# A change to a kernel

A Trainium2 kernel in raw Bass. Each change is traced through the code before it is run; then its result is given, and at the end why.

## The inputs

From the reference program:

~~~python
kernel_name = 'mk_seq_preln_d2_jaxref_r8_1499e8'
~~~

The reference program's inputs, by name, type and shape:

~~~text
L0_attn_hidden_states: float32 [4, 1024, 128]
L0_attn_wq: float32 [128, 128]
L0_attn_bq: float32 [128]
L0_attn_wk: float32 [128, 128]
L0_attn_bk: float32 [128]
L0_attn_wv: float32 [128, 128]
L0_attn_bv: float32 [128]
L0_attn_wo: float32 [128, 128]
L0_attn_bo: float32 [128]
L0_attn_wfq: float32 [128, 128]
L0_attn_bfq: float32 [128]
L0_attn_wfg: float32 [128, 128]
L0_attn_bfg: float32 [128]
L0_attn_up: float32 [16, 1, 8]
L0_attn_uz: float32 [16, 1, 8]
L0_ffn_gate_w: float32 [64, 128]
L0_ffn_gate_b: float32 [64]
L0_ffn_w1: float32 [64, 88, 128]
L0_ffn_w2: float32 [64, 128, 88]
L0_ffn_w3: float32 [64, 88, 128]
L0_ffn_ws1: float32 [176, 128]
L0_ffn_ws2: float32 [128, 176]
L0_ffn_ws3: float32 [176, 128]
L1_attn_ln1_g: float32 [128]
L1_attn_ln1_b: float32 [128]
L1_attn_wq: float32 [128, 128]
L1_attn_wk: float32 [128, 128]
L1_attn_wv: float32 [128, 128]
L1_attn_wo: float32 [128, 128]
L1_attn_bo: float32 [128]
L1_attn_ln2_g: float32 [128]
L1_attn_ln2_b: float32 [128]
L1_attn_w_ff1: float32 [128, 512]
L1_attn_b_ff1: float32 [512]
L1_attn_w_ff2: float32 [512, 128]
L1_attn_b_ff2: float32 [128]
L1_attn_w_d: float32 [128, 128]
L1_attn_b_d: float32 [128]
L1_ffn_router_w: float32 [8, 128]
L1_ffn_gate_w: float32 [8, 128, 256]
L1_ffn_gate_b: float32 [8, 256]
L1_ffn_up_w: float32 [8, 128, 256]
L1_ffn_up_b: float32 [8, 256]
L1_ffn_down_w: float32 [8, 256, 128]
L1_ffn_down_b: float32 [8, 128]
~~~

## The kernel

This version passes the check below. Parts that the changes do not touch are left out, as marked.

~~~python
from contextlib import ExitStack, contextmanager
import concourse.bass as bass
from concourse import mybir
F32 = mybir.dt.float32
F32R = mybir.dt.float32r
BF16 = mybir.dt.bfloat16
I32 = mybir.dt.int32
U32 = mybir.dt.uint32
ALU = mybir.AluOpType
ACT = mybir.ActivationFunctionType
X_AXIS = mybir.AxisListType.X
P = 128
D = 128
B, S = 4, 1024
NT = B * S // P
TB = S // P
H0, DH0 = 16, 8
GH = 4
NG = H0 // GH
R = 32
EPS = 1e-5
START = 1
E1, F1 = 8, 256
LS = 1
TPS = (2 * B * S // LS - E1) // P + E1
SLOT = D + 2
# ... lines 27 to 30 left out
def stand_alone(eng):
    eng.nop(nofuse=True)
class Steps:
    def __init__(self, eng, sem, base=0, alone=False):
        self.eng, self.sem, self.base, self.alone, self.n = eng, sem, base, alone, 0
    def done(self, ins):
        ins.then_inc(self.sem, 1)
        self.n += 1
# ... lines 39 to 42 left out
    def do(self, ins):
        self.done(ins)
        self.settle()
def project_batches(nc, t, sem, ps):
    ctx = ExitStack()
    with ctx:
        def sb(name, shape, dt=F32):
            return ctx.enter_context(nc.sbuf_tensor(name, shape, dt))
# ... lines 51 to 59 left out
        half = sb("half", [P, TB])
        xn = sb("xn", [P, TB, D])
        xT = sb("xT", [P, S])
# ... lines 63 to 68 left out
        g2 = sb("g2", [P, TB, H0])
# ... lines 70 to 72 left out
        loaded, st_own, own, rst, trd, turned, xts, act, pe = (sem("p1_" + n) for n in (
            "loaded", "stat_steps", "dve_steps", "rstd_ready", "xn_ready", "xn_turned", "xn_copied",
            "act_steps", "pe_steps"))
        tok, evac = sem("p1_qkv_ready"), sem("p1_qkv_taken")
        halfs = sem("p1_half_ready")
        block = ctx.enter_context(nc.Block())
        @block.sync
        def _(sp):
            def rows(b, counter):
# ... lines 82 to 99 left out
        STAT_STEPS, DVE_STEPS = TB + 2, 9
# ... lines 101 to 180 left out
        def _(a):
            a.wait_ge(loaded, N_LOADED)
            def turned_rows(b):
                a.wait_ge(turned, b + 1)
                a.activation(xT[:], t["tp"][:], ACT.Copy).then_inc(xts, 1)
# ... lines 186 to 206 left out
        def _(e):
            e.wait_ge(loaded, N_LOADED)
            def turn(b):
                e.wait_ge(trd, b + 1)
                for i in range(TB):
                    last = e.transpose(t["tp"][:, i * P:(i + 1) * P], xn[:, i, :], t["ident"][:])
                last.then_inc(turned, 1)
# ... lines 214 to 281 left out
class Ring:
    BANKS = 3
    def __init__(self, events, after=None, b=None):
        self.events, self.after = sorted(events, key=lambda x: x[0]), after
# ... lines 286 to 297 left out
    def bank(self, n):
        return (self.at + n) % self.BANKS
    def full(self, n):
# ... lines 301 to 303 left out
    def before(self, n):
# ... lines 305 to 308 left out
def attend(nc, t, sem, ps):
    ctx = ExitStack()
    with ctx:
        def sb(name, shape, dt=F32):
            return ctx.enter_context(nc.sbuf_tensor(name, shape, dt))
# ... lines 314 to 337 left out
        block = ctx.enter_context(nc.Block())
# ... lines 339 to 392 left out
        def _(sp):
            for s in t["spent1"]:
                sp.sem_clear(s)
            rows = t["ybuf"].rearrange("(p n) d -> p (n d)", p=P)
# ... lines 397 to 420 left out
        def _(pool):
            def build(b, u):
                v = b * NG + u
                s = Steps(pool, pool_own, v * POOL_STEPS, alone=True)
                s.settle()
                pool.wait_ge(qk_copied, v * 4)
                stand_alone(pool)
                build_rows(pool, t, bass.ds(b * TB, TB), u, s)
            for u in range(1, NG):
                build(0, u)
            with pool.Fori(1, B) as b:
                for u in range(NG):
                    pool.wait_ge(pv_done, (b * NG + u - NG + 1) * STEPS)
                    build(b, u)
        @block.tensor
        def _(e):
            def event(b, ring, n):
# ... lines 438 to 440 left out
                bank = tp[ring.bank(n)]
# ... lines 442 to 445 left out
                else:
                    _, was, w, half = ring.events[m]
# ... lines 448 to 478 left out
            def score_step(b, n, first):
                g, hf, kt, pair = n // 32, n // 16 % 2, n // 2 % 8, n % 2
# ... lines 481 to 530 left out
        def _(a):
            def operands(b, ring, n):
                _, kind, u, c = ring.events[n]
                bank = tp[ring.bank(n)]
# ... lines 535 to 539 left out
                else:
                    dst = {"Q": qT, "K": kT}[kind][u % NG]
# ... lines 542 to 566 left out
        def _(dve):
# ... lines 568 to 576 left out
            def event(b, ring, n):
                _, kind, u, at = ring.events[n]
                bank = tp[ring.bank(n)]
# ... lines 580 to 590 left out
                elif kind == "X":
                    dve.wait_ge(tp_full, ring.full(n))
                    h, i, c = at
                    dve.reduce_max(mx[:, h, i, c:c + 1], bank[:], X_AXIS).then_inc(tp_free, 1)
                    if at == LAST_ROWS:
                        row_maxima(b, u, ring, n)
            def body(b, first, last):
                ring = ring_of(b, first, last)
                for n in range(len(ring.events)):
                    event(b, ring, n)
# ... lines 601 to 605 left out
E0, K0, CAP, I0 = 64, 6, 64, 88
SI = 2 * I0
ROW = 2 * D
N_TOK = B * S
# ... lines 610 to 618 left out
        last = dve.tensor_scalar(out[:, k, :], src[:, tile, :], mv[:, 0, bass.ds(tile, 1)],
                                 mv[:, 1, bass.ds(tile, 1)], ALU.subtract, ALU.mult)
# ... lines 621 to 627 left out
    s.do(dve.scalar_tensor_tensor(out=tmp[:, 0, :], in0=tmp[:, 0, :], scalar=0.25, in1=tmp[:, 0, :],
                                  op0=ALU.mult, op1=ALU.mult))
    s.do(dve.tensor_tensor(mv[:, 1, :], tmp[:, 0, :], tmp[:, 1, :], ALU.add))
STATS_STEPS = 7
def output_projection(nc, t, sem, ps):
    ctx = ExitStack()
    with ctx:
        def sb(name, shape, dt=F32):
            return ctx.enter_context(nc.sbuf_tensor(name, shape, dt))
# ... lines 637 to 641 left out
        loaded, biased, taken, turned, turned_sb, proj, added, own, varr = (sem("p3_" + n) for n in (
            "loaded", "x_biased", "ctx_taken", "turned", "turned_copied", "projected", "added",
            "dve_steps", "var_ready"))
        block = ctx.enter_context(nc.Block())
        @block.sync
        def _(sp):
            for s in t["spent2"]:
                sp.sem_clear(s)
            for counter in (turned, added):
                sp.sem_inc(counter, START)
            sp.dma_start(wo[:], t["wo"]).then_inc(loaded, 16)
            sp.dma_start(bo[:], t["bo"].partition_broadcast(P)).then_inc(loaded, 16)
            load_weights(sp, t["w4"])
        @block.gpsimd
        def _(pool):
            pool.wait_ge(loaded, 32)
            with pool.Fori(0, NC) as c:
                pool.tensor_tensor(X[:, bass.ds(c * CH, CH), :], X[:, bass.ds(c * CH, CH), :],
                                   bo[:].unsqueeze(1).broadcast_to([P, CH, D]), ALU.add).then_inc(biased, 1)
            pool.wait_ge(own, STATS_STEPS)
            pool.tensor_tensor(mv[:, 1, :], mv[:, 1, :], t["neg_half"][:, 0:NT], ALU.pow).then_inc(varr, 1)
            pool.wait_ge(varr, 1)
        @block.scalar
        def _(a):
            def take(c, i):
                a.activation(ctile[:, i, :, :], att[:, bass.ds(c * CH, CH), :], ACT.Copy).then_inc(taken, 1)
            def body(c, i, first, last):
                if not last:
                    a.wait_ge(turned, START + c)
                    take(c + 1, 1 - i)
                a.wait_ge(turned, START + c + 1)
                a.activation(cT[:, i, :], ps[i][:], ACT.Copy).then_inc(turned_sb, 1)
            take(0, 0)
            chunks(a, body)
        @block.tensor
        def _(e):
            e.wait_ge(loaded, 32)
            def turn(c, i):
                e.wait_ge(taken, c + 1)
                for k in range(CH):
                    last = e.transpose(ps[i][:, k * P:(k + 1) * P], ctile[:, i, k, :], t["ident"][:])
                last.then_inc(turned, 1)
            def body(c, i, first, last_chunk):
                if not last_chunk:
                    turn(c + 1, 1 - i)
                e.wait_ge(turned_sb, c + 1)
                if not first:
                    e.wait_ge(added, START + c - 1)
                for k in range(CH):
                    last = e.matmul(ps[2 + i][:, k * D:(k + 1) * D], cT[:, i, k * P:(k + 1) * P], wo[:],
                                    start=True, stop=True)
                last.then_inc(proj, 1)
            turn(0, 0)
            chunks(e, body)
        @block.vector
        def _(dve):
# ... lines 698 to 700 left out
            def body(c, i, first, last):
                dve.wait_ge(proj, c + 1)
                dve.wait_ge(biased, c + 1)
                xc = X[:, bass.ds(c * CH, CH), :]
                dve.tensor_tensor(xc, xc, ps[2 + i][:].rearrange("p (k d) -> p k d", k=CH),
                                  ALU.add).then_inc(added, 1)
                if not first:
                    dve.wait_ge(added, START + c)
                    statistics(c - 1)
            chunks(dve, body)
            dve.wait_ge(added, START + NC)
# ... lines 712 to 714 left out
def load_weights(sp, w):
    for dst, src in w["transfers"]:
        sp.dma_start(dst, src).then_inc(w["loaded"], 16)
# ... lines 718 to 725 left out
def gate_and_shared(nc, t, sem, ps):
    ctx = ExitStack()
    with ctx:
        def sb(name, shape, dt=F32):
            return ctx.enter_context(nc.sbuf_tensor(name, shape, dt))
# ... lines 731 to 741 left out
        silu = sb("silu", [I0, 2 * CH * P])
        hid = sb("hid", [I0, 2, 2 * CH * P])
        X, mv, keys = t["X"], t["mv"], t["keys"]
        (pool_own, norm, turned, turned_sb, up, sil, hrd, down, gat, ex, own, kt, stored, ysum) = (
            sem("p4_" + n) for n in ("pool_steps", "x_normed", "turned", "turned_copied", "up_done", "silu_done",
                                     "hidden_ready", "down_done", "gate_done", "exp_done", "dve_steps",
                                     "keys_turned", "rows_stored", "z_added"))
        block = ctx.enter_context(nc.Block())
        rows = t["rows"].rearrange("(c k p) r -> c p k r", k=CH, p=P)
        DVE_STEPS, POOL_CHUNK = 6 + 3 * CH, 3
        FIRST = 1
        @block.sync
        def _(sp):
            for counter in (stored, hrd, ysum, kt, t["keys_in"]):
                sp.sem_inc(counter, START)
            with sp.Fori(0, NC // 2) as c2:
                for i in range(2):
                    c = 2 * c2 + i
                    sp.wait_ge(own, FIRST + (c + 1) * DVE_STEPS)
                    sp.dma_start(rows[c], xrow[:, i, :, :]).then_inc(stored, 16)
            sp.wait_ge(stored, START + 16 * NC)
        @block.gpsimd
        def _(pool):
# ... lines 765 to 767 left out
            def body(c, i, first, last):
                s = Steps(pool, pool_own, c * POOL_CHUNK, alone=True)
                score = xrow[:, i, :, D:D + E0]
                pool.wait_ge(own, FIRST + c * DVE_STEPS + 4)
                stand_alone(pool)
                s.do(pool.tensor_tensor(score, score, bc(den[:, i, :]), ALU.mult))
                s.do(pool.tensor_tensor(sel[:], score, gb[:].unsqueeze(1).broadcast_to([P, CH, E0]),
                                        ALU.add))
                pool.wait_ge(own, FIRST + c * DVE_STEPS + 6 + 2 * CH)
                stand_alone(pool)
                if not first:
                    pool.wait_ge(kt, START + c)
                    stand_alone(pool)
                s.do(pool.tensor_tensor(keyrow[:], mask[:], bc(tokv[:, bass.ds(c * CH, CH)]), ALU.mult))
                assert s.n == POOL_CHUNK
            chunks(pool, body)
        @block.scalar
        def _(a):
            def exponentials(c, i):
                a.wait_ge(own, FIRST + c * DVE_STEPS + 2)
                a.activation(xrow[:, i, :, D:D + E0], sc[:], ACT.Exp).then_inc(ex, 1)
            def body(c, i, first, last):
                a.wait_ge(up, c + 1)
                a.wait_ge(hrd, START + c)
                a.activation(silu[:], t["bank23"][0:I0, :], ACT.Silu).then_inc(sil, 1)
                if not last:
                    exponentials(c + 1, 1 - i)
            exponentials(0, 0)
            chunks(a, body)
        @block.tensor
        def _(e):
            e.wait_ge(loaded, LOADED)
            def turn(c, i):
                e.wait_ge(norm, c + 1)
                for k in range(CH):
                    last = e.transpose(ps[0][:, k * P:(k + 1) * P], xrow[:, i, k, 0:D], t["ident"][:])
                last.then_inc(turned, 1)
            def gate(c, i, first=False):
                e.wait_ge(turned_sb, c + 1)
                if not first:
                    e.wait_ge(own, FIRST + (c - 1) * DVE_STEPS + 2)
# ... lines 809 to 813 left out
            def turn_keys(c):
                e.wait_ge(pool_own, (c + 1) * POOL_CHUNK)
                e.wait_ge(t["keys_in"], START + c)
# ... lines 817 to 820 left out
            def down_rows(c, i):
                e.wait_ge(hrd, START + c + 1)
                e.wait_ge(ysum, START + c)
                for k in range(CH):
                    for f in range(2):
                        last = e.matmul(ps[6][:, k * D:(k + 1) * D],
                                        hid[:, i, f * CH * P + k * P:f * CH * P + (k + 1) * P],
                                        ws2[:, f, :], start=(f == 0), stop=(f == 1))
                last.then_inc(down, 1)
            def body(c, i, first, last_chunk):
                e.wait_ge(turned_sb, c + 1)
                e.wait_ge(hrd, START + c)
# ... lines 833 to 836 left out
                last.then_inc(up, 1)
# ... lines 838 to 851 left out
        def _(dve):
# ... lines 853 to 857 left out
            def turned_rows(c, i):
                dve.wait_ge(turned, c + 1)
                dve.tensor_copy(xnT[:, i, :], ps[0][:]).then_inc(turned_sb, 1)
# ... lines 861 to 888 left out
            def ranks(c, i):
                s = Steps(dve, own, FIRST + c * DVE_STEPS + 6 + 2 * CH, alone=True)
                s.settle()
                for k in range(CH):
                    s.done(dve.tensor_tensor_scan(xrow[:, i, k, D + E0:ROW], mask[:, k, :], zero[:],
                                                  0.0, ALU.add, ALU.add))
                assert 6 + 2 * CH + s.n == DVE_STEPS
            def hidden(c, i):
                dve.wait_ge(sil, c + 1)
                dve.tensor_tensor(hid[:, i, :], silu[:], t["bank45"][0:I0, :], ALU.mult).then_inc(hrd, 1)
            def finish(c):
                dve.wait_ge(kt, START + c + 1)
                dve.tensor_copy(keys[:, bass.ds(c * CH * P, CH * P)], ps[7][0:E0, :])\
                    .then_inc(t["keys_in"], 1)
                dve.wait_ge(down, c + 1)
                xc = X[:, bass.ds(c * CH, CH), :]
                dve.tensor_tensor(xc, xc, ps[6][:].rearrange("p (k d) -> p k d", k=CH),
                                  ALU.add).then_inc(ysum, 1)
            def body(c, i, first, last):
                sums(c, i)
                if not last:
                    if not first:
                        dve.wait_ge(stored, START + 16 * c)
                    normalise(c + 1, 1 - i)
                picks(c, i)
                if not last:
                    turned_rows(c + 1, 1 - i)
# ... lines 916 to 926 left out
            turned_rows(0, 0)
            logits(0, 0)
            chunks(dve, body)
            dve.wait_ge(t["keys_in"], START + NC)
def pick_slots(nc, t, sem, ps):
    ctx = ExitStack()
    with ctx:
        def sb(name, shape, dt=F32):
            return ctx.enter_context(nc.sbuf_tensor(name, shape, dt))
        half = N_TOK // 2
        fold = sb("fold", [P, half])
        work = sb("work", [P, half])
        first = sb("firstk", [P, CAP])
        both = sb("bothk", [E0, 2 * CAP])
        both2 = sb("bothk2", [E0, 2 * CAP])
        found = sb("found", [E0, CAP])
# ... lines 943 to 948 stand in the diff
            s.done(dve.tensor_copy(fold[0:E0, :], keys[:, 0:half]))
            s.do(dve.tensor_copy(fold[E0:P, :], keys[:, half:N_TOK]))
            def largest(out, a, b):
                for r in range(CAP // 8):
                    s.do(dve.max(out[:, r * 8:(r + 1) * 8], a[:]))
                    s.do(dve.match_replace(b[:], out[:, r * 8:(r + 1) * 8], a[:], 0.0))
                    a, b = b, a
            largest(first, fold, work)
            s.done(dve.tensor_copy(both[:, 0:CAP], first[0:E0, :]))
            s.do(dve.tensor_copy(both[:, CAP:2 * CAP], first[E0:P, :]))
            largest(found, both, both2)
            dve.wait_ge(turned, 1)
            v = ps[0][0:CAP, 0:E0].rearrange("p (j o) -> p j o", o=2)
            s.done(dve.tensor_copy(slotv[0:CAP, :], v[:, :, 0]))
            s.do(dve.tensor_copy(slotv[CAP:P, :], v[:, :, 1]))
            s.do(dve.tensor_scalar(t["tok"][:], slotv[:], -1.0, float(N_TOK), ALU.mult, ALU.add))
            s.do(dve.tensor_scalar(t["gidx"][:], t["tok"][:], float(N_TOK - 1), None, ALU.min))
            s.do(dve.tensor_scalar(t["full"][:], slotv[:], 0.0, None, ALU.is_gt))
            t["pick_steps"] = s.n
        @block.tensor
# ... lines 969 to 1150 stand in the diff
def rstd_of(pool, t, own, steps, ready):
    pool.wait_ge(own, steps)
    pool.tensor_tensor(t["mv"][:, 1, :], t["mv"][:, 1, :], t["neg_half"][:, 0:NT], ALU.pow).then_inc(ready, 1)
def expert_weights(nc, t, sb, sem):
    NF = F1 // P
    w = {"raw": sb("gateup7", [P, E1, 2, F1])}
    for n in ("high", "low"):
        w[n] = sb("gateup7" + n, [P, E1 * 2 * F1], F32R)
    w["down"] = sb("down7", [P, E1 * NF * D])
    w["loaded"], w["split_high"], w["split"] = (sem("w7_" + n) for n in ("loaded", "high_parts", "low_parts"))
    def load(sp):
        for i, n in enumerate(("gate_w1", "up_w1")):
            sp.dma_start(w["raw"][:, :, i, :], t[n].rearrange("e d f -> d e f")).then_inc(w["loaded"], 16)
        sp.dma_start(w["down"][:].rearrange("p (m d) -> p m d", d=D),
                     t["down_w1"].rearrange("e (n p) d -> p (e n) d", p=P)).then_inc(w["loaded"], 16)
    def split(pool):
# ... lines 1167 to 1169 left out
        for i in range(2):
            h = slice(i * HALF, (i + 1) * HALF)
            pool.tensor_copy(w["high"][:, h], raw[:, h]).then_inc(w["split_high"], 1)
        pool.wait_ge(w["split_high"], 2)
        for i in range(2):
            h = slice(i * HALF, (i + 1) * HALF)
# ... lines 1176 to 1180 left out
def combine(nc, t, sem, ps):
    ctx = ExitStack()
    with ctx:
        def sb(name, shape, dt=F32):
            return ctx.enter_context(nc.sbuf_tensor(name, shape, dt))
        YB = 4
        yk = sb("yk", [P, YB, CH, K0 * D])
# ... lines 1188 to 1190 left out
        ld = [sem(f"p7_rows_loaded_{i}") for i in range(YB)]
        summed, added, stat, own, var1, nrm = (sem("p7_" + n) for n in (
            "summed", "added", "stats", "dve_steps", "rstd_ready", "normed"))
        block = ctx.enter_context(nc.Block())
        y = t["ybuf"].rearrange("(c k p s) d -> c p k (s d)", k=CH, p=P, s=K0)
        @block.sync
        def _(sp):
            sp.sem_inc(summed, START)
            def load(c, i):
                sp.dma_start(yk[:, i, :, :], y[c]).then_inc(ld[i], 16)
            for c in range(YB):
                load(c, c)
            with sp.Fori(1, NC // YB) as c4:
                for i in range(YB):
                    c = YB * c4 + i
                    sp.wait_ge(summed, START + c - YB + 1)
                    load(c, i)
            load_weights(sp, t["w8"])
            t["w7"]["load"](sp)
        @block.gpsimd
        def _(pool):
            rstd_of(pool, t, own, STATS_STEPS, var1)
            rstd_of(pool, t, own, 2 * STATS_STEPS, var1)
            pool.wait_ge(var1, 2)
        @block.vector
        def _(dve):
# ... lines 1217 to 1219 left out
            def add(c, i, count, first=False):
# ... lines 1221 to 1228 left out
                dve.wait_ge(summed, START + c + 1)
# ... lines 1230 to 1241 left out
            def normalise(c):
                normalise_chunk(dve, XO[:, bass.ds(c * CH, CH), :], X, mv, c).then_inc(nrm, 1)
# ... lines 1244 to 1262 left out
def linear_attention(nc, t, sem, ps):
    ctx = ExitStack()
    with ctx:
        def sb(name, shape, dt=F32):
            return ctx.enter_context(nc.sbuf_tensor(name, shape, dt))
# ... lines 1268 to 1288 left out
        turned, kmm, qvm, q_turned, e_turned, ctx_done, applied, projected = (sem("p8_" + n) for n in (
# ... lines 1290 to 1294 left out
        block = ctx.enter_context(nc.Block())
# ... lines 1296 to 1302 left out
        def _(sp):
            for counter in (k_copied, v_copied, q_copied, added):
                sp.sem_inc(counter, START)
            load_weights(sp, t["w9"])
        @block.gpsimd
        def _(pool):
            t["w7"]["do_split"](pool)
            pool.wait_ge(ld, LOADED)
            with pool.Fori(0, B) as b:
                pool.wait_ge(nrm, (b + 1) * CB)
                xc = XO[:, bass.ds(b * TB, TB), :]
                pool.tensor_tensor(xc, xc, bo[:].unsqueeze(1).broadcast_to([P, TB, D]), ALU.add)\
                    .then_inc(biased, 1)
            rstd_of(pool, t, own2, STATS_STEPS, rst)
            pool.wait_ge(rst, 1)
        @block.tensor
        def _(e):
            e.wait_ge(ld, LOADED)
            def turn(c, i):
                e.wait_ge(nrm, c + 1)
                for k in range(CH):
                    last = e.transpose(ps[0][:, k * P:(k + 1) * P], h[:, i, k, :], t["ident"][:])
                last.then_inc(turned, 1)
            def project(c, i):
                e.wait_ge(h_copied, c + 1)
                e.wait_ge(k_copied, START + c)
                e.matmul(ps[1][:], wk[:], hT[:, i, :], start=True, stop=True).then_inc(kmm, 1)
                e.wait_ge(v_copied, START + c)
# ... lines 1331 to 1334 left out
            def turn_q(c):
                e.wait_ge(q_own, (c + 1) * Q_STEPS)
                e.wait_ge(q_copied, START + c)
# ... lines 1338 to 1341 left out
            def turn_k(b):
                e.wait_ge(k_exp, b + 1)
                e.wait_ge(added, START + b * CB)
# ... lines 1345 to 1355 left out
            def apply(b):
                e.wait_ge(k_own, (b + 1) * K_STEPS)
                e.wait_ge(q_copied, START + (b + 1) * CB)
# ... lines 1359 to 1391 left out
        def _(a):
            a.wait_ge(ld, LOADED)
            def copy_h(c, i):
                a.wait_ge(turned, c + 1)
                a.activation(hT[:, i, :], ps[0][:], ACT.Identity, bias=lncol[:, 1:2],
                             scale=lncol[:, 0:1]).then_inc(h_copied, 1)
            def copy_k(c):
                a.wait_ge(kmm, c + 1)
                a.activation(kT[:, bass.ds(c * W, W)], ps[1][:], ACT.Copy).then_inc(k_copied, 1)
# ... lines 1401 to 1408 left out
            def copy_q(c):
                a.wait_ge(q_turned, c + 1)
                a.activation(qT[:, bass.ds(c * W, W)], ps[4][:], ACT.Copy).then_inc(q_copied, 1)
# ... lines 1412 to 1419 left out
            def copy_applied(b):
                a.wait_ge(applied, b + 1)
                a.activation(aT[:], t["bank67"], ACT.Copy).then_inc(a_copied, 1)
# ... lines 1423 to 1445 left out
        def _(dve):
# ... lines 1447 to 1474 left out
            def maxima_k(b):
                s = Steps(dve, k_own, b * K_STEPS)
                dve.wait_ge(k_copied, START + (b + 1) * CB)
# ... lines 1478 to 1485 left out
            def add(b):
# ... lines 1487 to 1492 left out
                dve.wait_ge(added, START + (b + 1) * CB)
                for k in range(TB):
                    dve.bn_stats(stats[:, b * TB + k, :], XO[:, b * TB + k, :]).then_inc(stat, 1)
            def body(b, first, last):
# ... lines 1497 to 1499 left out
                if not last:
                    dve.wait_ge(turned, b * CB + 1)
# ... lines 1502 to 1543 left out
def feed_and_experts(nc, t, sem, ps):
    ctx = ExitStack()
    with ctx:
        def sb(name, shape, dt=F32):
            return ctx.enter_context(nc.sbuf_tensor(name, shape, dt))
        NF = FF // P
        W = 2 * F1
        RB, XB, YB = 4, 4, 4
        CPS, LIST = NC // LS, N_TOK // LS
        wf1, wf2, wd, lncol, bf1, bf2, bd, ld = (t["w9"][n] for n in ("wf1", "wf2", "wd", "ln", "bf1", "bf2",
                                                                      "bd", "loaded"))
        LOADED = 16 * len(t["w9"]["transfers"])
        rw, before, ones, slot0, tok2, tilenum, fills, biases, ld10 = (t["w10"][n] for n in (
# ... lines 1557 to 1566 left out
        rows = sb("slotrows", [P, RB, CH, SLOT])
# ... lines 1568 to 1583 left out
        xg = sb("xg7", [P, XB, SLOT])
        xh, xl = sb("xh7", [P, 2, P], F32R), sb("xl7", [P, 2, P], F32R)
        sil, hid, hidT = (sb(n, [P, 2, F1]) for n in ("sil7", "hid7", "hidT7"))
        yo, dest = sb("yo7", [P, YB, D]), sb("dest7", [P, 2 * YB], I32)
        nrm, turned, hts, f1, gl, xoturned, xots, d1, xs, stat, own, rst, xb_r = (
# ... lines 1589 to 1602 left out
        xturned, xhs, xls, up, sl, hd, hturned, hTs, dn, yo_r, dest_r = (sem("p11_" + n) for n in (
# ... lines 1604 to 1607 left out
        block = ctx.enter_context(nc.Block())
# ... lines 1609 to 1653 left out
        def _(pool):
# ... lines 1655 to 1668 left out
            def send(c, k):
# ... lines 1670 to 1672 left out
                for a in range(2):
                    pool.indirect_dma_start(
                        out=t["slots"],
                        out_offset=bass.IndirectOffsetOnAxis(ap=slot[:, c * CH + k, a:a + 1], axis=0),
                        in_=rows[:, c % RB, k, :], in_offset=None).then_inc(scat[c % RB], 16)
            def result_out(n):
# ... lines 1679 to 1681 left out
                pool.indirect_dma_start(
                    out=t["ypair"],
                    out_offset=bass.IndirectOffsetOnAxis(ap=dest[:, n % (2 * YB):n % (2 * YB) + 1], axis=0),
                    in_=yo[:, n % YB, :], in_offset=None, bounds_check=2 * N_TOK - 1,
                    oob_is_err=False).then_inc(yout[n % YB], 16)
# ... lines 1687 to 1703 left out
        def _(e):
            e.wait_ge(ld, LOADED)
            def turn(c):
                e.wait_ge(nrm, c + 1)
                if c:
                    e.wait_ge(hts, c)
                for k in range(CH):
                    last = e.transpose(ps[0][:, k * P:(k + 1) * P], h[:, c % 2, k, :], t["ident"][:])
                last.then_inc(turned, 1)
# ... lines 1713 to 1763 left out
            def product(c):
                bank = ps[5 + 2 * (c % 2)]
# ... lines 1766 to 1811 left out
            def turn_tile(n):
                e.wait_ge(xld[n % XB], 16 * (n // XB + 1))
                if n >= 2:
                    e.wait_ge(xls, n - 1)
                e.transpose(ps[n % 2][:, 0:P], xg[:, n % XB, 0:D], t["ident"][:]).then_inc(xturned, 1)
            def gate_up(n):
# ... lines 1818 to 1822 left out
                bank = ps[2 + n % 2][:]
# ... lines 1824 to 1830 left out
                e.matmul(bank, xh[:, n % 2, :], w_low[:, at], start=False, stop=True).then_inc(up, 1)
# ... lines 1832 to 1839 left out
            def down(n):
# ... lines 1841 to 1844 left out
                bank = ps[6 + n % 2][:, 0:D]
# ... lines 1846 to 1868 left out
        def _(a):
            a.wait_ge(ld, LOADED)
            def turned_rows(c):
                a.wait_ge(turned, c + 1)
                if c >= 2:
                    a.wait_ge(f1, (c - 1) * NF)
                a.activation(hT[:, c % 2, :], ps[0][:], ACT.Identity, bias=lncol[:, 1:2],
                             scale=lncol[:, 0:1]).then_inc(hts, 1)
            def turned_sources(c):
# ... lines 1878 to 1880 left out
                a.activation(xoT[:, c % 2, :], ps[6][:], ACT.Copy).then_inc(xots, 1)
# ... lines 1882 to 1888 left out
            def router_rows(c):
# ... lines 1890 to 1892 left out
                a.activation(xfT[:], ps[6][:], ACT.Copy).then_inc(rts, 1)
# ... lines 1894 to 1896 left out
            a.activation(wf2T[:], ps[5][:], ACT.Copy).then_inc(w2ts, 1)
            for c in range(NC + 3):
# ... lines 1899 to 1902 left out
                if c == 0:
                    a.wait_ge(wfdm, 1)
                    a.activation(wfd[:], ps[5][:], ACT.Copy).then_inc(wfd_r, 1)
# ... lines 1906 to 1910 left out
            def high(n):
                a.wait_ge(xturned, n + 1)
                if n >= 2:
                    a.wait_ge(up, n - 1)
                a.activation(xh[:, n % 2, :], ps[n % 2][:, 0:P], ACT.Copy).then_inc(xhs, 1)
            def silu(n):
                a.wait_ge(up, n + 1)
                if n >= 2:
                    a.wait_ge(hd, n - 1)
                a.activation(sil[:, n % 2, :], ps[2 + n % 2][:, 0:F1], ACT.Silu).then_inc(sl, 1)
            def hidden_rows(n):
                a.wait_ge(hturned, n + 1)
                if n >= 2:
                    a.wait_ge(dn, n - 1)
                a.activation(hidT[:, n % 2, :], ps[4 + n % 2][:, 0:F1], ACT.Copy).then_inc(hTs, 1)
# ... lines 1926 to 1935 left out
        def _(dve):
            dve.wait_ge(ld, LOADED)
            dve.tensor_copy(bf2rep[:], bf2[:].broadcast_to([P, P])).then_inc(rep_r, 1)
            def normalise(c):
                if c >= 2:
                    dve.wait_ge(turned, c - 1)
# ... lines 1942 to 2068 left out
            def low(n):
                dve.wait_ge(xhs, n + 1)
                if n >= 2:
                    dve.wait_ge(up, n - 1)
                dve.tensor_tensor(xl[:, n % 2, :], ps[n % 2][:, 0:P], f32(xh[:, n % 2, :]), ALU.subtract)\
                    .then_inc(xls, 1)
                dve.wait_ge(xld[n % XB], 16 * (n // XB + 1))
# ... lines 2076 to 2085 left out
            def result(n):
                dve.wait_ge(dn, n + 1)
                if n >= YB:
                    dve.wait_ge(yout[n % YB], 16 * (n // YB))
                dve.tensor_copy(yo[:, n % YB, :], ps[6 + n % 2][:, 0:D]).then_inc(yo_r, 1)
            def add_pairs(c):
                dve.wait_ge(yld[c % 4], 16 * (c // 4 + 1))
                for a, done in ((0, first_r), (1, both_r)):
                    for k in range(CH):
# ... lines 2095 to 2097 left out
                        dve.scalar_tensor_tensor(out=X[:, tile, :], in0=yk[:, c % 4, k, a * D:(a + 1) * D],
                                                 scalar=pw[:, a, tile:tile + 1], in1=X[:, tile, :],
                                                 op0=ALU.mult, op1=ALU.add).then_inc(done, 1)
# ... lines 2101 to 2113 left out
def network(nc, t):
    with ExitStack() as ctx:
        def sb(name, shape, dt=F32, c=ctx):
            return c.enter_context(nc.sbuf_tensor(name, shape, dt))
        def sem(name):
            return ctx.enter_context(nc.semaphore(name))
# ... lines 2120 to 2128 left out
        ps = [psum[:, i * 512:(i + 1) * 512] for i in range(8)]
# ... lines 2130 to 2133 left out
        ident = sb("ident", [P, P])
# ... lines 2135 to 2140 left out
        with nc.Block() as block:
            @block.sync
            def _(sp):
                sp.dma_start(ident[:], t["ident"]).then_inc(consts, 16)
                sp.wait_ge(consts, 16)
            @block.gpsimd
            def _(pool):
                pool.memset(t["neg_half"][:], -0.5)
        t["ident"] = ident
        t["w4"] = gate_weights(t, sb, sem)
        with ExitStack() as c:
            t["qkv"] = sb("qkv", [P, NT, 3 * D], F32, c)
            t["att"] = t["qkv"][:, :, 0:D]
            with ExitStack() as c2:
                t["gco"] = sb("gco", [P, NT, 2, H0], F32, c2)
                attention_buffers(t, lambda n, shape, dt=F32: sb(n, shape, dt, c2), sem)
                with passing() as (own_sem, t["spent1"]):
                    project_batches(nc, t, own_sem, ps)
                with passing() as (own_sem, t["spent2"]):
                    attend(nc, t, own_sem, ps)
            output_projection(nc, t, sem, ps)
# ... lines 2162 to 2167 stand in the diff
                pick_slots(nc, t, sem, ps)
            routed_experts(nc, t, sem, ps)
        t["XO"] = sb("XO", [P, NT, D])
        t["w7"] = expert_weights(nc, t, sb, sem)
        t["w8"], t["w9"], t["w10"] = (weights(t, sb, sem) for weights in (
            linear_weights, feed_forward_weights, router_weights))
        combine(nc, t, sem, ps)
        linear_attention(nc, t, sem, ps)
        feed_and_experts(nc, t, sem, ps)
def constants(np):
    u = np.arange(S, dtype=np.float64) - S // 2
    u2_low = np.mod(u * u, 128)
    one = np.ones(S)
    krows = np.stack([u * u - u2_low, u2_low, u * u - u2_low, u2_low, u, u, -one, -one], -1)
    part = np.arange(P)
    return {
        "ident": np.eye(P, dtype=np.float32),
# ... lines 2185 to 2187 left out
        "before": np.triu(np.ones((P, P)), 1).astype(np.float32),
        "ones": np.ones((P, P), np.float32),
        "slot0": np.broadcast_to(np.tile(N_TOK // LS * np.arange(E1) + 1, CH), (P, CH * E1)).astype(np.float32),
        "tok2": (2 * (P * np.arange(NT)[None] + part[:, None])).astype(np.float32),
        "tilenum": np.broadcast_to(np.arange(TPS), (P, TPS)).astype(np.float32),
        "fills": np.broadcast_to(P * np.arange(NT), (P, NT)).astype(np.float32),
        "tokv": (N_TOK - P * np.arange(NT)[None] - part[:, None]).astype(np.float32),
    }
def kernel(**inputs):
# ... lines 2197 to 2204 left out
    for n in ("wq", "wk", "wv", "wo", "wfq", "wfg", "bq", "bk", "bv", "bo", "bfq", "bfg", "up", "uz"):
# ... lines 2206 to 2208 left out
    arrays["ws2T"] = f0["ws2"].T.reshape(2, I0, D).transpose(1, 0, 2)
    arrays["w1T"] = f0["w1"].transpose(2, 0, 1).reshape(D, E0 * I0)
    arrays["w3T"] = f0["w3"].transpose(2, 0, 1).reshape(D, E0 * I0)
    arrays["w2T"] = f0["w2"].transpose(2, 0, 1).reshape(I0, E0 * D)
# ... lines 2213 to 2225 left out
    t["rows"] = nc.dram_tensor("token_rows", (N_TOK, ROW), F32, kind="Internal").ap()
    t["ybuf"] = nc.dram_tensor("pick_rows", (N_TOK * K0, D), F32, kind="Internal").ap()
# ... lines 2228 to 2232 left out
~~~

## The check

Each version is built for the chip and then run in the instruction-level simulator with its race detector on. The run must end, and the outputs must be finite and agree with the reference within bounds. A version can fail by a data race, a semaphore race, a deadlock, NaN or inf, wrong values, a read of memory that it has not written, or a refusal by the build. The simulator fills memory that was never written with NaN and refuses most reads of bytes that still belong to an earlier tile.

## Change 1, to the kernel above

~~~diff
--- before.py
+++ after.py
@@ -943,6 +943,11 @@
         keys, slotv = t["keys"], t["slotv"]
         own, turned = sem("p5_dve_steps"), sem("p5_turned")
         block = ctx.enter_context(nc.Block())
+        @block.sync
+        def _(sp):
+            for g in range(WB5):
+                t["w5"]["load_up"](sp, g)
+                t["w5"]["load_down"](sp, g)
         @block.vector
         def _(dve):
             s = Steps(dve, own)
@@ -969,182 +974,171 @@
         def _(e):
             e.wait_ge(own, t["pick_steps"] - 5)
             e.transpose(ps[0][0:CAP, 0:E0], found[:], t["ident"][0:E0, 0:E0]).then_inc(turned, 1)
+GT5 = 4
+EG5 = 2 * GT5
+WB5 = 2
+def pick_weights(t, sb, sem):
+    w = {"up": sb("w1b", [P, WB5, 2, EG5 * I0]), "down": sb("w2b", [I0, WB5, EG5 * D])}
+    w["up_in"], w["down_in"] = ([sem(f"p6_{n}_weights_{i}") for i in range(WB5)] for n in ("up", "down"))
+    def load_up(sp, g):
+        for a, n in enumerate(("w1T", "w3T")):
+            sp.dma_start(w["up"][:, g % WB5, a, :], t[n][:, g * EG5 * I0:(g + 1) * EG5 * I0])\
+                .then_inc(w["up_in"][g % WB5], 16)
+    def load_down(sp, g):
+        sp.dma_start(w["down"][:, g % WB5, :], t["w2T"][:, g * EG5 * D:(g + 1) * EG5 * D])\
+            .then_inc(w["down_in"][g % WB5], 16)
+    w["load_up"], w["load_down"] = load_up, load_down
+    return w
 def routed_experts(nc, t, sem, ps):
     ctx = ExitStack()
     with ctx:
         def sb(name, shape, dt=F32):
             return ctx.enter_context(nc.sbuf_tensor(name, shape, dt))
-        GT = 4
-        NGR = E0 // 2 // GT
-        EG = 2 * GT
-        w1 = sb("w1b", [P, 2, EG * I0])
-        w3 = sb("w3b", [P, 2, EG * I0])
-        w2 = sb("w2b", [I0, 2, EG * D])
-        xg = [sb(f"xg{i}", [P, GT, ROW]) for i in range(2)]
-        sidx = [sb(f"sidx{i}", [P, GT], I32) for i in range(2)]
-        didx = [sb(f"didx{i}", [P, GT], I32) for i in range(2)]
-        yo = [sb(f"yo{i}", [P, GT, D]) for i in range(2)]
-        xT = sb("xgT", [P, GT * P])
-        silu = sb("silu5", [I0, GT * P])
-        hid = sb("hid5", [I0, 2, GT * P])
-        sr = sb("scorerank", [P, 2, GT, 2])
-        dst = sb("dstf", [P, NGR * GT])
-        w13, wd = ([sem(f"p6_{n}_weights_{i}") for i in range(2)] for n in ("up", "down"))
-        (ixr, dxr, gth, turned, turned_sb, up, sil, hrd, down, own, sct, freed, yrd) = (
-            sem("p6_" + n) for n in (
-                "index_ready", "target_ready", "gathered", "turned", "turned_copied", "up_done",
-                "silu_done", "hidden_ready", "down_done", "dve_steps", "scattered", "scatter_over",
-                "y_ready"))
+        GT, EG = GT5, EG5
+        NGR = E0 // EG
+        XB, YB, AHEAD = 4, 4, 3
+        up_w, down_w, up_in, down_in = (t["w5"][n] for n in ("up", "down", "up_in", "down_in"))
+        xg = sb("xg5", [P, XB, GT, ROW])
+        yo = sb("yo5", [P, YB, GT, D])
+        xT = sb("xgT", [P, 2, GT * P])
+        silu, hid = sb("silu5", [I0, 2, GT * P]), sb("hid5", [I0, 2, GT * P])
+        sr = sb("scorerank", [P, NGR, GT, 2])
+        dst, dsti = sb("dstf", [P, NGR * GT]), sb("dsti", [P, NGR * GT], I32)
+        gth = [sem(f"p6_rows_in_{i}") for i in range(XB)]
+        sct = [sem(f"p6_rows_out_{i}") for i in range(YB)]
+        turned, turned_sb, up, sil, hrd, down, own, yrd = (sem("p6_" + n) for n in (
+            "turned", "turned_copied", "up_done", "silu_done", "hidden_ready", "down_done", "dve_steps",
+            "y_ready"))
         block = ctx.enter_context(nc.Block())
         DVE_STEPS = EG + 4
         tok, full, gidx = t["tok"], t["full"], t["gidx"]
-        def groups(eng, body):
-            for g in range(2):
-                body(g, g, g, False, 0)
-            with eng.Fori(1, NGR // 2 - 1) as g2:
-                for i in range(2):
-                    body(2 * g2 + i, i, 2, False, g2)
-            body(NGR - 2, 0, 2, False, NGR // 2 - 1)
-            body(NGR - 1, 1, 2, True, NGR // 2 - 1)
+        came = lambda g: 16 * GT * (g // XB + 1)
         @block.sync
         def _(sp):
-            for counter in (up, down, yrd, hrd, freed):
-                sp.sem_inc(counter, START)
-            def body(g, i, before, last, pair):
-                if before >= 2:
-                    sp.wait_ge(up, START + g - 1)
-                sp.dma_start(w1[:, i, :], t["w1T"][:, bass.ds(g * EG * I0, EG * I0)]).then_inc(w13[i], 16)
-                sp.dma_start(w3[:, i, :], t["w3T"][:, bass.ds(g * EG * I0, EG * I0)]).then_inc(w13[i], 16)
-                if before >= 2:
-                    sp.wait_ge(down, START + g - 1)
-                sp.dma_start(w2[:, i, :], t["w2T"][:, bass.ds(g * EG * D, EG * D)]).then_inc(wd[i], 16)
-            groups(sp, body)
+            for g in range(WB5, NGR):
+                sp.wait_ge(up, g - WB5 + 1)
+                t["w5"]["load_up"](sp, g)
+                sp.wait_ge(down, g - WB5 + 1)
+                t["w5"]["load_down"](sp, g)
         @block.gpsimd
         def _(pool):
-            def gather(g, i, before):
-                if before:
-                    pool.wait_ge(gth, g * 16 * GT)
-                if before >= 2:
-                    pool.wait_ge(turned, g - 1)
-                    pool.wait_ge(own, (g - 1) * DVE_STEPS)
-                stand_alone(pool)
-                pool.tensor_copy(sidx[i][:], gidx[:, bass.ds(g * GT, GT)]).then_inc(ixr, 1)
-                pool.wait_ge(ixr, g + 1)
+            def gather(g):
+                if g >= XB:
+                    pool.wait_ge(turned, g - XB + 1)
+                    pool.wait_ge(own, (g - XB + 1) * DVE_STEPS)
+                    stand_alone(pool)
+                for k in range(GT):
+                    pool.indirect_dma_start(
+                        out=xg[:, g % XB, k, :], out_offset=None, in_=t["rows"],
+                        in_offset=bass.IndirectOffsetOnAxis(ap=gidx[:, g * GT + k:g * GT + k + 1], axis=0)
+                    ).then_inc(gth[g % XB], 16)
+            def scatter(g):
+                pool.wait_ge(own, (g + 1) * DVE_STEPS)
+                pool.wait_ge(yrd, g + 1)
                 stand_alone(pool)
                 for k in range(GT):
                     pool.indirect_dma_start(
-                        out=xg[i][:, k, :], out_offset=None, in_=t["rows"],
-                        in_offset=bass.IndirectOffsetOnAxis(ap=sidx[i][:, k:k + 1], axis=0)
-                    ).then_inc(gth, 16)
-            def scatter(g, i, before):
-                if before:
-                    pool.wait_ge(sct, g * 16 * GT)
-                pool.sem_inc(freed, 1)
-                pool.wait_ge(own, (g + 1) * DVE_STEPS)
-                stand_alone(pool)
-                pool.tensor_copy(didx[i][:], dst[:, bass.ds(g * GT, GT)]).then_inc(dxr, 1)
-                pool.wait_ge(dxr, g + 1)
-                pool.wait_ge(yrd, START + g + 1)
-                stand_alone(pool)
+                        out=t["ybuf"],
+                        out_offset=bass.IndirectOffsetOnAxis(ap=dsti[:, g * GT + k:g * GT + k + 1], axis=0),
+                        in_=yo[:, g % YB, k, :], in_offset=None, bounds_check=N_TOK * K0 - 1,
+                        oob_is_err=False).then_inc(sct[g % YB], 16)
+            for g in range(AHEAD):
+                gather(g)
+            for g in range(NGR):
+                scatter(g)
+                if g + AHEAD < NGR:
+                    gather(g + AHEAD)
+            for i in range(YB):
+                pool.wait_ge(sct[i], 16 * GT * (NGR // YB))
+        @block.tensor
+        def _(e):
+            def turn(g):
+                e.wait_ge(gth[g % XB], came(g))
+                if g >= 2:
+                    e.wait_ge(turned_sb, g - 1)
                 for k in range(GT):
-                    pool.indirect_dma_start(
-                        out=t["ybuf"], out_offset=bass.IndirectOffsetOnAxis(ap=didx[i][:, k:k + 1], axis=0),
-                        in_=yo[i][:, k, :], in_offset=None, bounds_check=N_TOK * K0 - 1,
-                        oob_is_err=False).then_inc(sct, 16)
-            def body(g, i, before, last, pair):
-                if not last:
-                    gather(g + 1, 1 - i, before + 1)
-                if before:
-                    scatter(g - 1, 1 - i, before - 1)
-                if last:
-                    scatter(g, i, before)
-            gather(0, 0, 0)
-            groups(pool, body)
-            pool.wait_ge(sct, 16 * GT * NGR)
+                    last = e.transpose(ps[g % 2][:, k * P:(k + 1) * P], xg[:, g % XB, k, 0:D], t["ident"][:])
+                last.then_inc(turned, 1)
+            def hidden_rows(g):
+                e.wait_ge(turned_sb, g + 1)
+                e.wait_ge(up_in[g % WB5], 32 * (g // WB5 + 1))
+                if g >= 2:
+                    e.wait_ge(hrd, g - 1)
+                for a in range(2):
+                    for x in range(EG):
+                        last = e.matmul(ps[2 + 2 * a + g % 2][0:I0, x * CAP:(x + 1) * CAP],
+                                        up_w[:, g % WB5, a, x * I0:(x + 1) * I0],
+                                        xT[:, g % 2, x * CAP:(x + 1) * CAP], start=True, stop=True)
+                last.then_inc(up, 1)
+            def down_rows(g):
+                e.wait_ge(down_in[g % WB5], 16 * (g // WB5 + 1))
+                e.wait_ge(hrd, g + 1)
+                if g >= 2:
+                    e.wait_ge(yrd, g - 1)
+                for x in range(EG):
+                    last = e.matmul(ps[6 + g % 2][(x % 2) * CAP:(x % 2 + 1) * CAP, (x // 2) * D:(x // 2 + 1) * D],
+                                    hid[:, g % 2, x * CAP:(x + 1) * CAP], down_w[:, g % WB5, x * D:(x + 1) * D],
+                                    start=True, stop=True)
+                last.then_inc(down, 1)
+            turn(0)
+            for g in range(NGR):
+                hidden_rows(g)
+                if g + 1 < NGR:
+                    turn(g + 1)
+                if g:
+                    down_rows(g - 1)
+            down_rows(NGR - 1)
         @block.scalar
         def _(a):
-            with a.Fori(0, NGR) as g:
-                a.wait_ge(up, START + g + 1)
-                a.activation(silu[:], ps[1][0:I0, :], ACT.Silu).then_inc(sil, 1)
-        @block.tensor
-        def _(e):
-            def turn(g, i):
-                e.wait_ge(gth, (g + 1) * 16 * GT)
-                for k in range(GT):
-                    last = e.transpose(ps[0][:, k * P:(k + 1) * P], xg[i][:, k, 0:D], t["ident"][:])
-                last.then_inc(turned, 1)
-            def down_rows(g, i, pair):
-                e.wait_ge(wd[i], (pair + 1) * 16)
-                e.wait_ge(hrd, START + g + 1)
-                e.wait_ge(yrd, START + g)
-                for x in range(EG):
-                    last = e.matmul(ps[3][(x % 2) * CAP:(x % 2 + 1) * CAP, (x // 2) * D:(x // 2 + 1) * D],
-                                    hid[:, i, x * CAP:(x + 1) * CAP], w2[:, i, x * D:(x + 1) * D],
-                                    start=True, stop=True)
-                last.then_inc(down, 1)
-            def body(g, i, before, last_group, pair):
-                e.wait_ge(turned_sb, g + 1)
-                e.wait_ge(w13[i], (pair + 1) * 32)
-                e.wait_ge(hrd, START + g)
-                for w, bank in ((w1, 1), (w3, 2)):
-                    for x in range(EG):
-                        last = e.matmul(ps[bank][0:I0, x * CAP:(x + 1) * CAP],
-                                        w[:, i, x * I0:(x + 1) * I0], xT[:, x * CAP:(x + 1) * CAP],
-                                        start=True, stop=True)
-                last.then_inc(up, 1)
-                if before:
-                    down_rows(g - 1, 1 - i, pair if i else pair - 1)
-                if last_group:
-                    down_rows(g, i, pair)
-                else:
-                    turn(g + 1, 1 - i)
-            turn(0, 0)
-            groups(e, body)
+            def turned_rows(g):
+                a.wait_ge(turned, g + 1)
+                a.activation(xT[:, g % 2, :], ps[g % 2][:], ACT.Copy).then_inc(turned_sb, 1)
+            turned_rows(0)
+            for g in range(NGR):
+                a.wait_ge(up, g + 1)
+                if g >= 2:
+                    a.wait_ge(hrd, g - 1)
+                a.activation(silu[:, g % 2, :], ps[2 + g % 2][0:I0, :], ACT.Silu).then_inc(sil, 1)
+                if g + 1 < NGR:
+                    turned_rows(g + 1)
         @block.vector
         def _(dve):
-            def addresses(g, i, before):
+            def addresses(g):
                 s = Steps(dve, own, g * DVE_STEPS)
-                dve.wait_ge(gth, (g + 1) * 16 * GT)
-                if before >= 2:
-                    dve.wait_ge(yrd, START + g - 1)
+                dve.wait_ge(gth[g % XB], came(g))
                 for k in range(GT):
-                    v = xg[i][:, k, D:ROW].rearrange("p (a e) -> p a e", a=2)
                     for o in range(2):
-                        h = slice(o * CAP, (o + 1) * CAP)
-                        s.done(dve.tensor_copy(sr[h, i, k, :], v[h, :, bass.ds(g * EG + 2 * k + o, 1)]
-                                               .squeeze(2)))
+                        half, e = slice(o * CAP, (o + 1) * CAP), g * EG + 2 * k + o
+                        v = xg[half, g % XB, k, D:ROW].rearrange("p (a e) -> p a e", a=2)
+                        s.done(dve.tensor_copy(sr[half, g, k, :], v[:, :, e]))
                 s.settle()
-                s.do(dve.tensor_tensor(sr[:, i, :, 0], sr[:, i, :, 0], full[:, bass.ds(g * GT, GT)], ALU.mult))
-                d = dst[:, bass.ds(g * GT, GT)]
-                s.do(dve.scalar_tensor_tensor(out=d, in0=tok[:, bass.ds(g * GT, GT)],
-                                              scalar=float(K0), in1=sr[:, i, :, 1], op0=ALU.mult,
-                                              op1=ALU.add))
-                s.do(dve.scalar_tensor_tensor(out=d, in0=full[:, bass.ds(g * GT, GT)],
-                                              scalar=-8.0, in1=d, op0=ALU.mult, op1=ALU.add))
-                s.do(dve.tensor_scalar(d, d, 7.0, None, ALU.add))
+                gs = slice(g * GT, (g + 1) * GT)
+                s.do(dve.tensor_tensor(sr[:, g, :, 0], sr[:, g, :, 0], full[:, gs], ALU.mult))
+                s.do(dve.scalar_tensor_tensor(out=dst[:, gs], in0=tok[:, gs], scalar=float(K0),
+                                              in1=sr[:, g, :, 1], op0=ALU.mult, op1=ALU.add))
+                s.do(dve.scalar_tensor_tensor(out=dst[:, gs], in0=full[:, gs], scalar=-8.0, in1=dst[:, gs],
+                                              op0=ALU.mult, op1=ALU.add))
+                s.do(dve.tensor_scalar(dsti[:, gs], dst[:, gs], 7.0, None, ALU.add))
                 assert s.n == DVE_STEPS
-            def turned_rows(g):
-                dve.wait_ge(turned, g + 1)
-                dve.tensor_copy(xT[:], ps[0][:]).then_inc(turned_sb, 1)
-            def results(g, i):
-                dve.wait_ge(freed, START + g)
-                dve.wait_ge(down, START + g + 1)
-                dve.tensor_tensor(yo[i][:], ps[3][:].rearrange("p (k d) -> p k d", k=GT),
-                                  sr[:, i, :, 0].unsqueeze(2).broadcast_to([P, GT, D]),
+            def results(g):
+                if g >= YB:
+                    dve.wait_ge(sct[g % YB], 16 * GT * (g // YB))
+                dve.wait_ge(down, g + 1)
+                dve.tensor_tensor(yo[:, g % YB, :, :], ps[6 + g % 2][:].rearrange("p (k d) -> p k d", k=GT),
+                                  sr[:, g, :, 0].unsqueeze(2).broadcast_to([P, GT, D]),
                                   ALU.mult).then_inc(yrd, 1)
-            def body(g, i, before, last, pair):
+            addresses(0)
+            for g in range(NGR):
                 dve.wait_ge(sil, g + 1)
-                dve.tensor_tensor(hid[:, i, :], silu[:], ps[2][0:I0, :], ALU.mult).then_inc(hrd, 1)
-                if before:
-                    results(g - 1, 1 - i)
-                if last:
-                    results(g, i)
-                else:
-                    addresses(g + 1, 1 - i, before + 1)
-                    turned_rows(g + 1)
-            addresses(0, 0, 0)
-            turned_rows(0)
-            groups(dve, body)
+                if g >= 2:
+                    dve.wait_ge(down, g - 1)
+                dve.tensor_tensor(hid[:, g % 2, :], silu[:, g % 2, :], ps[4 + g % 2][0:I0, :], ALU.mult)\
+                    .then_inc(hrd, 1)
+                if g:
+                    results(g - 1)
+                if g + 1 < NGR:
+                    addresses(g + 1)
+            results(NGR - 1)
 H1, DH1 = 4, 32
 FF = 4 * D
 KSCALE = DH1 ** -0.25
@@ -2162,6 +2156,7 @@
         with ExitStack() as c:
             for n, dt in (("slotv", F32), ("tok", F32), ("full", F32), ("gidx", I32)):
                 t[n] = sb(n, [P, E0 // 2], dt, c)
+            t["w5"] = pick_weights(t, lambda n, shape: sb(n, shape, F32, c), sem)
             with ExitStack() as c2:
                 t["keys"] = sb("keys", [E0, N_TOK], F32, c2)
                 gate_and_shared(nc, t, sem, ps)
~~~

### Trace

1. The diff, hunk by hunk.
 - `pick_slots`: a new sync block issues `load_up` and `load_down` for g = 0, 1.
 - Module level: `GT5`=4, `EG5`=8, `WB5`=2. `pick_weights` allocates `w1b` [128,2,2,704], `w2b` [88,2,1024] and four semaphores.
 - `routed_experts`: dynamic loops become unrolled loops over NGR=8. `xg5` and `yo5` have four slots; `xT`, silu and hid have two. `sr` and `dsti` have a place per group. Semaphores `gth` and `sct` are per slot, START offsets go, and all eight PSUM banks are used. The xT copy moves from vector to scalar.
 - `network`: `t["w5"]` is allocated in `c`, before `gate_and_shared`.

2. First writes into the weights. Does a load hit bytes still in use? `t["w5"]` lives in `c`, entered after `output_projection`, and stays allocated through `routed_experts`, so no other tile shares it meanwhile. Slots 0 and 1 are first written in `pick_slots`, whose other engines never touch them. The loads may outlive that block, but tensor waits `up_in[g % WB5]` for `32 * (g // WB5 + 1)`: two DMAs of 16, so 32 for g=0. `down_in` takes one DMA, 16. These semaphores come from the network-level `sem`, so they persist. Both constants are module globals defined before any call. Closed.

3. Weight reuse. For g=2 sync waits `up` ≥ 1, and `hidden_rows(0)` is the last reader of slot 0; then `down` ≥ 1 for `down_rows(0)`. For g=7: `up` ≥ 6 is `hidden_rows(5)`, slot 1. Could two loads fill one count? `load_up(2)` comes after `up` reached 1, which lies behind tensor's wait for 32, so 64 is reachable only by the second pair. Likewise for `down_in`, where 32 follows `down`=1.

4. Gather slots. `gather(0..2)` and `gather(3)` write fresh slots. `gather(4)` waits `turned` ≥ 1 and `own` ≥ 12, covering both readers of slot 0, `turn(0)` and `addresses(0)`. `gather(7)` waits `turned` ≥ 4 and `own` ≥ 48. `came(g)` is 64 for g=0..3 and 128 for g=4..7; each semaphore gets 4×16 per group, and the second group is issued only after both waiters of 64 passed. The old serialising `gth` wait went with the shared counter; with separate counters, groups in flight cannot mix. Offsets are read directly from `gidx`, I32, written by vector in the earlier block.

5. `addresses`. Operand shapes: `xg[half, slot, k, 128:256]` becomes [64,2,64], and `v[:, :, e]` is [64,2], matching `sr[half, g, k, :]`. e reaches 7*8+6+1=63, in bounds. Eight `done` plus four `do` equal DVE_STEPS=12. `s.settle()` stands between the copies and the first product, and each `do` settles, so the same-engine read after write that the Trainium skill's Vector page warns of is guarded by a semaphore. The last op writes I32 from F32, as the `gidx` instruction does. For an empty slot tok=4096 and full=0, so the value is at least 4096*6+7, above `N_TOK * K0 - 1`, and the write is dropped. Full slots give 6*tok + rank − 1 as before.

6. Scatter. `scatter(g)` waits `own` ≥ 12(g+1) and `yrd` ≥ g+1. Can `own` reach 12(g+1) early? Increments are only on vector; `addresses(g+1)` begins after the settles of g. The `dsti` columns are per group, so nothing overwrites them while the DMA reads. `results(4)` waits `sct[0]` ≥ 64 before overwriting `yo` slot 0; `results(7)` waits `sct[3]` ≥ 64. The end waits 128 on each of four, 2 groups × 64.

7. Transposes and xT. `turn(2)` writes bank 0 and waits `turned_sb` ≥ 1, the ACT read of bank 0. `turn(7)` waits 6. `turned_rows(2)` overwrites xT slot 0, read by `hidden_rows(0)`: on scalar it follows the wait `up` ≥ 2, which covers it. Bank collision between ACT reading bank 0 and PE writing bank 1: different banks, which the PSUM page of the Trainium skill allows.

8. Hidden. `hidden_rows(g)` writes banks 2+g%2 and 4+g%2. For g=2 it waits `hrd` ≥ 1: the vector product of g=0 read bank 4, and that product followed `sil`, so scalar's read of bank 2 is done. Silu slot: scalar waits `hrd` ≥ g−1, vector's last read. Hid slot: vector waits `down` ≥ g−1, `down_rows(g-2)`. At g=7 all three are 6. Does vector read bank 4 before PE finished? `sil` ≥ g+1 implies `up` ≥ g+1, incremented on the last matmul of both a.

9. Down. `down_rows(2)` writes bank 6 and waits `yrd` ≥ 1, the `results(0)` read; `down_rows(7)` waits 6 for bank 7. Each matmul starts its own region: disjoint columns, or partitions 0–63 against 64–127, in different quadrants, single shot with no later accumulation. All 512 columns and 128 partitions are written before `results` reads them.

10. Is there a cycle? Tensor order: turn 0; hidden 0, turn 1; hidden 1, turn 2, down 0; hidden 2, turn 3, down 1; and on. `turn(4)` (trip 3) needs `gather(4)`, issued after `scatter(1)`, which needs `results(1)`, vector trip 2, which needs `down_rows(1)`, tensor trip 2. Earlier, so satisfied. `hidden_rows(3)` needs `load_up(3)`, behind the sync wait `down` ≥ 1, tensor trip 1. Vector trip 2: product 2, `results(1)`, `addresses(3)`; `gather(3)` follows `scatter(0)`, which needs `yrd` 1, vector trip 1. The last trip: `turn(7)` at trip 6 needs `gather(7)`, after `scatter(4)`, after `results(4)`, vector trip 5, after `down_rows(4)`, tensor trip 5. `results(4)` also needs `sct[0]` 64 from `scatter(0)`, long done. No cycle.

11. START removal. `up`, `down`, `yrd` and `hrd` now start at 0, and every printed wait on them has dropped START as well; `freed` and the index counters have no remaining user. `wait_ge(…, g - 1)` appears only under g ≥ 2, so thresholds are at least 1.

12. Space. Weights keep 11264+8192=19456 bytes but now live through gate and pick. Routed buffers grow by 8192 (xg) + 4096 (yo) + 2048 each for xT and silu, about 16 KiB. `qkv`, 49152 bytes, and the attention buffers are already released by then, and `keys` before the routed stage. The full total cannot be formed; nothing printed suggests crowding. Semaphores: 17 become 20; the total is in unseen lines.

13. Weighing. The riskiest new access is `gather(g + AHEAD)` overwriting an `xg5` slot while vector may still read it; the `turned` and `own` waits close that. Next is the prefetch crossing the block boundary, closed by `up_in` and `down_in`. No printed line leaves an access unordered, and the remaining doubt is only capacity. The forecast is that it passes.

Verdict before the run: it passes the check (chance of passing: 88 in 100).

### Result

The version passed the check. It also gave the right result on a Trainium2 chip.

## Why change 1 passed

A near version failed with a data race:

~~~text
RaceCondition: Single-core race (core 0)
WRITE(scorerank) without proper synchronization with prior op READ(scorerank) which is DVE instruction #1631, but this WRITE is only synchronized with DVE instructions through #1629.
Prior Instruction I-13291 : DVE TensorTensor wait:S[p6_down_done]>=1 out=[dt.float32@yo5_set:[[2048, 128], [1, 512]]] in=[dt.float32@psum_set+3072:[[4096, 128], [1, 512]], dt.float32@scorerank_set:[[16, 128], [2, 4], [0, 128]]] op=AluOpType.mult  update:S[p6_y_ready]++1
Current Instruction I-13293 : DVE TensorCopy wait:S[p6_rows_in_2]>=64 out=[dt.float32@scorerank_set:[[16, 64], [1, 2]]] in=[dt.float32@xg5_set+2192:[[4096, 64], [64, 2]]]  update:S[p6_dve_steps]++1
~~~

From that version to this one:

~~~diff
--- before.py
+++ after.py
@@ -1003,5 +1003,5 @@
         xT = sb("xgT", [P, 2, GT * P])
         silu, hid = sb("silu5", [I0, 2, GT * P]), sb("hid5", [I0, 2, GT * P])
-        sr = sb("scorerank", [P, 2, GT, 2])
+        sr = sb("scorerank", [P, NGR, GT, 2])
         dst, dsti = sb("dstf", [P, NGR * GT]), sb("dsti", [P, NGR * GT], I32)
         gth = [sem(f"p6_rows_in_{i}") for i in range(XB)]
@@ -1111,10 +1111,10 @@
                         half, e = slice(o * CAP, (o + 1) * CAP), g * EG + 2 * k + o
                         v = xg[half, g % XB, k, D:ROW].rearrange("p (a e) -> p a e", a=2)
-                        s.done(dve.tensor_copy(sr[half, g % 2, k, :], v[:, :, e]))
+                        s.done(dve.tensor_copy(sr[half, g, k, :], v[:, :, e]))
                 s.settle()
                 gs = slice(g * GT, (g + 1) * GT)
-                s.do(dve.tensor_tensor(sr[:, g % 2, :, 0], sr[:, g % 2, :, 0], full[:, gs], ALU.mult))
+                s.do(dve.tensor_tensor(sr[:, g, :, 0], sr[:, g, :, 0], full[:, gs], ALU.mult))
                 s.do(dve.scalar_tensor_tensor(out=dst[:, gs], in0=tok[:, gs], scalar=float(K0),
-                                              in1=sr[:, g % 2, :, 1], op0=ALU.mult, op1=ALU.add))
+                                              in1=sr[:, g, :, 1], op0=ALU.mult, op1=ALU.add))
                 s.do(dve.scalar_tensor_tensor(out=dst[:, gs], in0=full[:, gs], scalar=-8.0, in1=dst[:, gs],
                                               op0=ALU.mult, op1=ALU.add))
@@ -1126,5 +1126,5 @@
                 dve.wait_ge(down, g + 1)
                 dve.tensor_tensor(yo[:, g % YB, :, :], ps[6 + g % 2][:].rearrange("p (k d) -> p k d", k=GT),
-                                  sr[:, g % 2, :, 0].unsqueeze(2).broadcast_to([P, GT, D]),
+                                  sr[:, g, :, 0].unsqueeze(2).broadcast_to([P, GT, D]),
                                   ALU.mult).then_inc(yrd, 1)
             addresses(0)
~~~

The place that could most easily have broken is `scorerank`. `results(g - 1)` reads it as a multiplier, and `addresses(g + 1)` follows directly on the same engine. With two slots, groups g−1 and g+1 share one. In the near version the message names the pair: the `yo5` multiply waiting `p6_down_done` >= 1 is `results(0)`, and the copy waiting `p6_rows_in_2` >= 64 is `addresses(2)`; both used slot 0. The multiply increments `yrd`, yet `addresses` waits only on `gth[g % XB]` before its copies, so nothing orders the write after the read.

The rule comes from the message: program order on the vector engine did not count as synchronization for this write after read. The removed code had two slots too, and was protected by `dve.wait_ge(yrd, START + g - 1)` inside `addresses`, which the change drops.

In this version `sr = sb("scorerank", [P, NGR, GT, 2])` and `sr[half, g, k, :]` give each of the 8 groups its own place, so `addresses(g + 1)` writes bytes no earlier group reads. Within a group, `results(g)` waits `down` >= g+1, behind `hrd` and the vector product of group g, and `s.do` settles each step.

The trace in hindsight. The forecast was right, but no step tested the deciding place: step 1 notes that `sr` has "a place per group", and step 6 draws the consequence only for `dsti`. That `addresses` lost its `yrd` wait is never listed. Step 13 ranks the `xg5` overwrite as the riskiest access, while the near run shows the risk was `scorerank`.

The count "17 become 20" in step 12 is true: the old set is 4 weight semaphores plus 13, so 17, and the new one is 4 + 4 + 4 + 8 = 20. Its growth omits hid, which stays at two slots, and `sr` rises by 192 bytes; the sum holds roughly. 

Step 12 rested on left-out lines for capacity; the pass settles that doubt. Step 5 relied on the body of `settle`, which is left out.

To carry over. When a rewrite drops a wait that guarded a reused slot, check each buffer that wait covered, including a write after a read on the same vector engine, and confirm that every one got its own place or another wait.
